# A change to a kernel

A Trainium2 kernel in raw Bass. Each change is traced through the code before it is run; then its result is given, and at the end why.

## The inputs

The reference program's inputs, by name, type and shape:

~~~text
x: float32 [32, 256, 256]
ctx_1024: float32 [32, 256, 256]
_lenS2: int32 [32]
mask_1x1xSxS2_ff0: float32 [1, 1, 256, 256]
g_xattn: float32 [2]
g_ffn: float32 [2]
L0_xattn_Wq: float32 [256, 256]
L0_xattn_Wk: float32 [256, 256]
L0_xattn_Wv: float32 [256, 256]
L0_xattn_Wd: float32 [256, 256]
L0_xattn_W1: float32 [256, 1024]
L0_xattn_b1: float32 [1024]
L0_xattn_W2: float32 [1024, 256]
L0_xattn_b2: float32 [256]
L0_xattn_g1: float32 [256]
L0_xattn_be1: float32 [256]
L0_xattn_g2: float32 [256]
L0_xattn_be2: float32 [256]
L0_ffn_clip_x: float32 [1]
L0_ffn_clip_down: float32 [1]
L0_ffn_w_gate: float32 [704, 256]
L0_ffn_w_up: float32 [704, 256]
L0_ffn_w_down: float32 [256, 704]
L1_xattn_Wq: float32 [256, 1024]
L1_xattn_Wk: float32 [256, 1024]
L1_xattn_Wv: float32 [256, 1024]
L1_xattn_Wo: float32 [1024, 256]
L1_ffn_w_gate: float32 [768, 256]
L1_ffn_w_up: float32 [768, 256]
L1_ffn_w_down: float32 [256, 768]
~~~

## The kernel

This version passes the check below. Parts that the changes do not touch are left out, as marked.

~~~python
import concourse.bass as bass
from concourse import mybir
from contextlib import ExitStack
F32 = mybir.dt.float32
F32R = mybir.dt.float32r
BF16 = mybir.dt.bfloat16
I8 = mybir.dt.int8
I16 = mybir.dt.int16
ALU = mybir.AluOpType
ACT = mybir.ActivationFunctionType
AX = mybir.AxisListType
P = 128
B, S, D = 32, 256, 256
TT = S // P
DT = D // P
H = 16
FF = 1024
FT = FF // P
EPS = 1e-5
LOWEST = -3.4028234e38
def raw(ap):
    return ap.bitcast(F32)
class Tiles:
# ... lines 24 to 26 left out
    def sb(self, name, shape, dt=F32):
        return self.ctx.enter_context(self.nc.sbuf_tensor(f"{self.prefix}_{name}", shape, dt))
    def ps(self, name, shape, dt=F32):
        return self.ctx.enter_context(self.nc.psum_tensor(f"{self.prefix}_{name}", shape, dt))
    def sem(self, name):
        self.sems.append(self.nc.alloc_semaphore(f"{self.prefix}_{name}"))
        return self.sems[-1]
    def loop_sem(self, name):
        self.primed.append(self.sem(name))
        return self.primed[-1]
    def prime(self):
        engines = (self.nc.sync, self.nc.scalar, self.nc.vector, self.nc.gpsimd, self.nc.tensor)
        for k, sem in enumerate(self.primed):
            engines[k % len(engines)].sem_inc(sem, 1)
# ... lines 41 to 50 left out
        last = nc.tensor.matmul(out, w_hi, x_hi, start=False, stop=stop and k == n - 1)
# ... lines 52 to 55 left out
    def on(self, off):
        return self.n is None or 0 <= self.n + off < self.count
# ... lines 58 to 62 left out
    def at(self, off=0):
        return lambda per, k: self.value(2 * per, (self.c + off) * per + k + 1)
    def alternate(self, off):
        return lambda k: self.value(16, (self.c + off) // 2 * 16 + k + 1)
    def par(self, off=0):
# ... lines 68 to 70 left out
def run_bodies(eng, body, first=-2, last=1, count=B):
# ... lines 72 to 78 left out
def run_unrolled(body, first, last, count=B):
    for n in range(first, count + last):
        body(Body(0, n, n, count))
def masked_attention(nc, prefix, x_in, ctx_in, x_out, xn_out, w, gates, g_xattn, g_ffn, all_absmax, ident, eps_tile, minus_half):
    gate, absmax = gates[:, 0:1], all_absmax[:, 0:1]
    DH = 16
    RT = 32
    HPT = P // DH
    ROWS = P // RT
    QT = H // HPT
    STEPS = H
    ZT = H // HPT
    EB, PB, SB, MB, RING = 4, 6, 4, 4, 12
    SC = 2
    LAG = 4
    granules = [(0, "H1", -2, 2), (1, "H2", -2, 0), (2, "H3", -2, 1), (3, "CT", 1, 2), (3, "Y", -2, 0), (4, "Y", -2, 0),
                (5, "XT", 1, 1), (6, "Y", -2, 0), (7, "O", -1, 2), (8, "Y", -2, 0), (9, "Q", 1, 1), (11, "K", 1, 0),
                (13, "X5", -1, 2), (14, "V", 1, 0), (15, "H0", -1, 1)]
# ... lines 97 to 99 left out
    for place, (_, m, _, _) in enumerate(granules):
        parts.setdefault(m, []).append(place)
    bank_of = {m: bank for _, m, _, bank in granules}
    outlets = [((s + 1) % STEPS, m, off - (s + 1) // STEPS)
               for s, m, off, _ in (granules[places[-1]] for places in parts.values())]
    with ExitStack() as outer:
        t = Tiles(nc, outer, prefix)
        split = lambda name, shape: (t.sb(name + "_hi", shape, F32R), t.sb(name + "_lo", shape, F32R))
# ... lines 108 to 114 stand in the diff
        with ExitStack() as inner:
            ti = Tiles(nc, inner, prefix + "w")
# ... lines 117 to 136 stand in the diff
                    sp.dma_start(gate_raw[:, 0:2], g_xattn.partition_broadcast(P)).then_inc(gate_loaded, 16)
# ... lines 138 to 155 stand in the diff
                                            pattern=[[-1, P]], channel_multiplier=1).then_inc(ident_done, 1)
                @block.scalar
                def _(act):
                    act.wait_ge(scaled, 1)
                    for n, name in enumerate(names):
                        act.wait_ge(loaded[name], 16)
                        nc.scalar.copy(dst[name][0][:], stage[name][:]).then_inc(hi_ready, 1)
                    act.wait_ge(gate_loaded, 32)
                    nc.scalar.activation(gates[:], gate_raw[:], ACT.Tanh)
                @block.vector
                def _(dve):
# ... lines 167 to 181 stand in the diff
        x, ctx, x_res = t.sb("x", [P, 2, TT, D]), t.sb("ctx", [P, 2, TT, D]), t.sb("x_res", [P, 2, TT, D])
        stats = t.sb("stats", [P, 4, TT, 6])
        mean_var = t.sb("mean_var", [P, 4, TT, 2])
        var_eps, rstd = t.sb("var_eps", [P, 4, TT]), t.sb("rstd", [P, 4, TT])
        mean_rstd, shift, zeros = t.sb("mean_rstd", [P, 4, TT]), t.sb("shift", [P, 4, TT]), t.sb("zeros", [P, TT])
        xn = t.sb("xn", [P, 3, TT, D])
        xT, cT, x5T = split("xT", [P, DT, S]), split("cT", [P, DT, S]), split("x5T", [P, DT, S])
# ... lines 189 to 199 left out
        hT = split("hT", [P, FT, S])
        tile_max = t.sb("tile_max", [P, 1])
        ps_scores = [t.ps(f"ps_scores{i}", [P, TT, S]) for i in range(SC)]
        ps_pT = [t.ps(f"ps_pT{i}", [P, TT, TT, P]) for i in range(2)]
        ps_z = t.ps("ps_z", [P, 512])
        ps_misc = [t.ps(f"ps_misc{i}", [P, 512]) for i in range(3)]
# ... lines 206 to 208 left out
        full, hi, done = ({m: t.loop_sem(f"{kind}_{m}") for m in parts} for kind in ("full", "hi", "done"))
# ... lines 210 to 224 left out
        def whole(m):
            return ps_misc[bank_of[m]][:, :].rearrange("p (j s) -> p j s", j=2)
        with nc.Block() as block:
# ... lines 228 to 249 left out
            def _(pe):
                def wait_for_bank(b, m):
# ... lines 252 to 258 left out
                    if users[j] == "O":
                        pe.wait_ge(x5_normal, b.at(off - back)(TT, TT))
                    else:
                        pe.wait_ge(done[users[j]], b.at(off - back)(1, 1))
                def transposes(out, src):
                    for d in range(DT):
                        for tt in range(TT):
                            last = nc.tensor.transpose(out[:, d * S + tt * P:d * S + (tt + 1) * P],
                                                       src[:, tt, d * P:(d + 1) * P], ident[:])
                    return last
                def project(out, wt, src, tile0):
                    for j in range(2):
                        c = slice((tile0 + j) * P, (tile0 + j + 1) * P)
                        last = matmul_split(nc, out[:, j * S:(j + 1) * S],
                                            [((wt[0][:, k, c], wt[1][:, k, c]), (src[0][:, k, :], src[1][:, k, :]))
                                             for k in range(DT)])
                    return last
# ... lines 276 to 285 stand in the diff
                    return matmul_split(nc, out[:, tt * D:(tt + 1) * D],
                                        [((src[0][:, k, c], src[1][:, k, c]), (wt[0][:, k, :], wt[1][:, k, :]))
                                         for k in range(tiles)])
                def granule(b, m, off, part, of):
                    if part == 0:
# ... lines 291 to 296 left out
                    elif m == "XT":
                        pe.wait_ge(xn_done, at(TT, TT))
                        last = transposes(out, xn[:, b.batch(off) % 3])
                    elif m == "X5":
                        pe.wait_ge(x5_done, at(1, 1))
                        last = transposes(out, x5)
                    elif m == "Q":
                        pe.wait_ge(done["XT"], at(1, 1))
                        last = project(out, wq, xT, 0)
                    elif m == "K":
                        pe.wait_ge(done["CT"], at(1, 1))
                        last = project(out, wk, cT, 0)
                    elif m == "V":
                        pe.wait_ge(done["CT"], at(1, 1))
                        for tt in range(TT):
                            last = token_rows(out, cT, wv, tt, DT)
# ... lines 313 to 316 left out
                    elif m[0] == "H":
                        pe.wait_ge(done["X5"], at(1, 1))
                        last = hidden(out, 2 * int(m[1]))
                    elif m == "Y":
                        tt, pair = part // 2, part % 2
                        c = slice(tt * P, (tt + 1) * P)
                        for g in (2 * pair, 2 * pair + 1):
                            pe.wait_ge(done[f"H{g}"], at(1, 1))
# ... lines 325 to 329 left out
                def pair_scores(b, s):
                    tile, half, row = s // HPT, s % HPT // ROWS, s % ROWS
                    if s == 0:
                        pe.wait_ge(done["Q"], b.at()(1, 1))
                        pe.wait_ge(done["K"], b.at()(1, 1))
                    pe.wait_ge(max_done, b.at()(2 * STEPS, 2 * (s - SC + 2)))
                    passes = [(1, 0), (0, 1), (0, 0)]
                    for qt in range(TT):
                        for n, (q_half, k_half) in enumerate(passes):
                            for j in range(2):
                                rows_j = slice((row + j) * RT, (row + j + 1) * RT)
                                ins = nc.tensor.matmul(ps_scores[(s + j) % SC][:, qt, :],
# ... lines 342 to 344 left out
                                if qt == TT - 1 and n == len(passes) - 1:
                                    ins.then_inc(scores_full, 1)
                def body(b):
                    for s in range(STEPS):
# ... lines 349 to 351 left out
                        if exists and r % HPT == HPT - 1:
                            z, off = r // HPT, -1 if s < LAG + 2 else 0
                            first = STEPS * b.n + s - LAG - 2 - (HPT - 1)
                            pe.wait_ge(pT_done, b.at()(STEPS, s - LAG - 2 + 1))
                            if z == 0:
                                pe.wait_ge(done["V"], b.at(off)(1, 1))
                            pe.wait_ge(z_done, b.at(off)(ZT, z))
                            for kt in range(TT):
                                for half in range(2):
                                    for row in range(ROWS):
                                        last = nc.tensor.matmul(
                                            ps_z[RT * row:RT * (row + 1), 0:S],
                                            v[:, b.par(off), kt, z * ROWS + row, 2 * half:2 * half + 2, :],
                                            pT[:, (first + half * ROWS + row) % RING, kt, :], start=kt == 0 and half == 0,
# ... lines 366 to 368 left out
                        if exists:
# ... lines 370 to 372 left out
                            for kt in range(TT):
                                for qt in range(TT):
                                    last = nc.tensor.transpose(ps_pT[r % 2][:, kt, qt, :],
                                                               probs[:, held, qt, kt * P:(kt + 1) * P], ident[:])
                            last.then_inc(pT_full, 1)
                        for place, (slot, m, off, _) in enumerate(granules):
                            if slot == s and b.on(off):
                                granule(b, m, off, parts[m].index(place), len(parts[m]))
                run_unrolled(body, -2, 2)
            @block.scalar
            def _(act):
# ... lines 384 to 394 stand in the diff
                                                       scale=own_half[:, half:half + 1])
                        ins.then_inc(hi[m], 1)
                    elif m == "Q":
                        act.wait_ge(scores_full, b.at(off - 1)(STEPS, 0))
                        nc.scalar.copy(qT[0][:, par, :, :], whole(m)).then_inc(hi[m], 1)
                    elif m == "XT":
                        act.wait_ge(full["Q"], at(1, 0))
                        nc.scalar.copy(xT[0][:, :, :], whole(m)).then_inc(hi[m], 1)
                    elif m == "CT":
                        act.wait_ge(full["K"], at(1, 0))
                        act.wait_ge(full["V"], at(1, 0))
                        nc.scalar.copy(cT[0][:, :, :], whole(m)).then_inc(hi[m], 1)
                    elif m == "X5":
                        act.wait_ge(full["H3"], at(1, 0))
                        nc.scalar.copy(x5T[0][:, :, :], whole(m)).then_inc(hi[m], 1)
# ... lines 410 to 414 left out
                def background(b, s):
                    if s == LN_Y[2] and b.on(-2):
                        normalize(b, -2, 2, y, y, y_normal)
                    if s == LN_O[2] and b.on(-1):
                        act.wait_ge(full["X5"], b.at(-1)(1, 0))
                        act.wait_ge(x5_b2_done, b.at(-1)(1, 0))
                        normalize(b, -1, 1, x5, ps_misc[bank_of["O"]][:, :].rearrange("p (t d) -> p t d", d=D), x5_normal)
# ... lines 422 to 430 left out
                def body(b):
                    for s in range(STEPS):
                        exists, r = step(b, s - LAG - 3)
                        if exists and r % HPT == HPT - 1:
                            z, off = r // HPT, -1 if s < LAG + 3 else 0
                            act.wait_ge(z_full, b.at(off)(ZT, z + 1))
                            if z == 0:
# ... lines 438 to 444 stand in the diff
                            head = STEPS * b.n + s - LAG
                            act.wait_ge(pT_full, b.at()(STEPS, s - LAG + 1))
                            if head >= RING and (head - RING) % HPT == 0:
                                act.wait_ge(z_full, (head - RING) // HPT + 2)
                            nc.scalar.copy(pT[:, head % RING], ps_pT[r % 2][:].rearrange("p k q c -> p k (q c)")).then_inc(pT_done, 1)
# ... lines 450 to 459 left out
            def _(dve):
# ... lines 461 to 469 left out
                def outlet(b, m, off):
                    at, par = b.at(off), b.par(off)
                    if m == "V":
                        dve.wait_ge(full[m], at(1, 1))
                        dve.wait_ge(z_full, b.at(off - 1)(ZT, 0))
# ... lines 475 to 486 stand in the diff
                        ins.then_inc(done[m], 1)
                    elif m == "Q":
                        nc.vector.tensor_tensor(qT[1][:, par, :, :], whole(m), raw(qT[0][:, par, :, :]),
                                                ALU.subtract).then_inc(done[m], 1)
                    else:
                        high, low = {"XT": xT, "CT": cT, "X5": x5T}[m]
                        nc.vector.tensor_tensor(low[:, :, :], whole(m), raw(high[:, :, :]), ALU.subtract).then_inc(done[m], 1)
                def background(b, s):
                    if s == LN_Y[0] and b.on(-2):
                        dve.wait_ge(full["Y"], b.at(-2)(1, 1))
                        dve.wait_ge(x5_b2_done, b.at(-2)(1, 1))
                        nc.vector.tensor_tensor(flat(y[:]), ps_misc[bank_of["Y"]][:, :], flat(x5_b2[:]), ALU.add).then_inc(done["Y"], 1)
                        dve.wait_ge(done["Y"], b.at(-2)(1, 1))
                        statistics(b, -2, 2, y)
                    if s == LN_O[0] and b.on(-1):
                        dve.wait_ge(full["O"], b.at(-1)(1, 1))
                        statistics(b, -1, 1, ps_misc[bank_of["O"]][:, :].rearrange("p (t d) -> p t d", d=D))
# ... lines 504 to 506 left out
                    if s == LN_OUT[0] and b.on(-3):
# ... lines 508 to 511 left out
                        nc.vector.scalar_tensor_tensor(flat(x_new[:, par]), flat(y[:]), gate, flat(x_res[:, par]),
                                                       ALU.mult, ALU.add).then_inc(x_new_done, 1)
# ... lines 514 to 534 left out
                def body(b):
                    for s in range(STEPS):
                        maximum(b, s)
                        exists, r = step(b, s - LAG - 3)
                        if exists and r % HPT == HPT - 1:
                            z, off = r // HPT, -1 if s < LAG + 3 else 0
                            dve.wait_ge(z_hi_done, b.at(off)(ZT, z + 1))
                            nc.vector.tensor_tensor(zT[1][:, z, :], ps_z[:, 0:S], raw(zT[0][:, z, :]),
                                                    ALU.subtract).then_inc(z_done, 1)
# ... lines 544 to 554 left out
            def _(pool):
                nc.gpsimd.memset(zeros[:], 0.0).then_inc(zeroed, 1)
                pool.wait_ge(zeroed, 2)
                def inverse_deviation(b, off, n):
                    pool.wait_ge(mean_var_done[n], b.at(off)(TT, TT))
                    nc.gpsimd.tensor_tensor(var_eps[:, n, :], mean_var[:, n, :, 1], eps_tile[:], ALU.add).then_inc(var_eps_done[n], 1)
# ... lines 561 to 565 left out
                    nc.gpsimd.tensor_tensor(shift[:, n, :], zeros[:], mean_rstd[:, n, :], ALU.subtract).then_inc(shift_done[n], 1)
                def body(b):
                    row = lambda n: rows[n][:].unsqueeze(1).broadcast_to([P, TT, D])
                    for s in range(STEPS):
# ... lines 570 to 582 left out
                        if s == ADD_BE2 and b.on(-3):
                            pool.wait_ge(y_step, b.at(-3)(1, 1))
                            nc.gpsimd.tensor_tensor(y[:], y[:], row("be2"), ALU.add).then_inc(y_done, 1)
                        if s == BE1_XN and b.on(1):
                            pool.wait_ge(full["XT"], b.at(1)(1, 1))
                            held = xn[:, b.batch(1) % 3]
                            nc.gpsimd.tensor_tensor(held, held, row("be1"), ALU.add).then_inc(xn_be1_done, 1)
# ... lines 590 to 592 left out
                        if s == ADD_XN and b.on(-1):
                            pool.wait_ge(x5_step, b.at(-1)(1, 1))
                            pool.wait_ge(xn_be1_done, b.at(-1)(1, 1))
                            nc.gpsimd.tensor_tensor(x5[:], x5[:], xn[:, b.batch(-1) % 3], ALU.add).then_inc(x5_done, 1)
                        if s == ADD_B2 and b.on(-1):
                            pool.wait_ge(x5_done, b.at(-1)(1, 1))
                            pool.wait_ge(done["Y"], b.at(-1)(1, 0))
                            nc.gpsimd.tensor_tensor(x5_b2[:], x5[:], row("b2"), ALU.add).then_inc(x5_b2_done, 1)
                run_unrolled(body, -2, 3)
def wide_attention(nc, prefix, x_in, ctx_in, x_out, xn_out, w, gate, absmax, ident, eps_tile, minus_half):
    DH = 64
    QT = H * DH // P
    VG = H * DH // 512
    STEPS = H
# ... lines 607 to 609 left out
    SC = 4
# ... lines 611 to 615 left out
    for place, (_, m, _, _) in enumerate(granules):
# ... lines 617 to 621 left out
    with ExitStack() as outer:
# ... lines 623 to 626 left out
        with ExitStack() as inner:
            ti = Tiles(nc, inner, prefix + "w")
            names = ["Wq", "Wk", "Wv", "Wo"]
            stage = {n: ti.sb("stage_" + n, [P, QT, D] if n == "Wo" else [P, DT, H * DH]) for n in names}
            loaded = {n: ti.sem("loaded_" + n) for n in names}
            hi_ready, scaled = ti.sem("hi_ready"), ti.sem("scaled")
            with nc.Block() as block:
                @block.sync
                def _(sp):
                    for n in names:
                        sp.dma_start(stage[n][:], w[n].rearrange("(k p) n -> p k n", p=P)).then_inc(loaded[n], 16)
                @block.vector
                def _(dve):
                    dve.wait_ge(loaded["Wq"], 16)
                    nc.vector.tensor_scalar(stage["Wq"][:], stage["Wq"][:], DH ** -0.5, None, ALU.mult).then_inc(scaled, 1)
                    dve.wait_ge(scaled, 1)
                    for n, (name, dst) in enumerate([("Wq", wq), ("Wk", wk), ("Wv", wv), ("Wo", wo)]):
                        dve.wait_ge(loaded[name], 16)
                        nc.vector.tensor_copy(dst[0][:], stage[name][:]).then_inc(hi_ready, 1)
                        dve.wait_ge(hi_ready, n + 1)
                        nc.vector.tensor_tensor(dst[1][:], stage[name][:], raw(dst[0][:]), ALU.subtract)
# ... lines 648 to 670 left out
        full, hi, done = ({m: t.loop_sem(f"{kind}_{m}") for m in parts} for kind in ("full", "hi", "done"))
# ... lines 672 to 684 left out
        with nc.Block() as block:
# ... lines 686 to 707 left out
            def _(pe):
                def wait_for_bank(b, m):
# ... lines 710 to 716 left out
                    pe.wait_ge(done[users[j]], b.at(off - back)(1, 1))
# ... lines 718 to 730 left out
                def granule(b, m, off, part, of):
# ... lines 732 to 741 left out
                    elif m[0] == "Q":
                        pe.wait_ge(done["XT"], at(1, 1))
                        last = project(out, wq, xT, 2 * int(m[1]))
                    elif m[0] == "K":
                        pe.wait_ge(done["CT"], at(1, 1))
                        last = project(out, wk, cT, 2 * int(m[1]))
                    elif m[0] == "V":
                        pe.wait_ge(done["CT"], at(1, 1))
# ... lines 750 to 761 left out
                def pair_scores(b, s):
                    pair = s // 2
                    if pair % 2 == 0:
                        pe.wait_ge(done[f"Q{pair // 2}"], b.at()(1, 1))
                        pe.wait_ge(done[f"K{pair // 2}"], b.at()(1, 1))
                    pe.wait_ge(scores_free, b.at()(STEPS, s - SC + 2))
                    passes = [(1, 0), (0, 1), (0, 0)]
                    for qt in range(TT):
                        for n, (q_half, k_half) in enumerate(passes):
                            for j in range(2):
                                rows = slice(j * DH, (j + 1) * DH)
                                ins = nc.tensor.matmul(ps_scores[(s + j) % SC][:, qt, :],
                                                       qT[q_half][rows, pair, qt * P:(qt + 1) * P], kT[k_half][rows, pair, :],
                                                       start=n == 0, stop=n == len(passes) - 1)
                                if qt == TT - 1 and n == len(passes) - 1:
                                    ins.then_inc(scores_full, 1)
                def body(b):
                    for s in range(STEPS):
# ... lines 780 to 782 left out
                        if exists and r % 4 == 3:
                            zp, off = r // 4, -1 if s < 5 else 0
                            pe.wait_ge(pT_done, b.at()(STEPS, s - 5 + 1))
                            if zp == 0:
                                for m in done:
                                    if m[0] == "V":
                                        pe.wait_ge(done[m], b.at(off)(1, 1))
# ... lines 790 to 817 left out
            def whole(m):
                return ps_misc[bank_of[m]][:, :].rearrange("p (j s) -> p j s", j=2)
            @block.scalar
            def _(act):
                def outlet(b, m, off):
# ... lines 823 to 831 left out
                    nc.scalar.copy(destination(m, 0), whole(m)).then_inc(hi[m], 1)
                def body(b):
                    for s in range(STEPS):
# ... lines 835 to 845 left out
                        if exists and r % 4 == 3:
                            zp, off = r // 4, -1 if s < 6 else 0
                            act.wait_ge(z_full, b.at(off)(ZP, zp + 1))
                            if zp == 0:
                                act.wait_ge(full["O"], b.at(off)(1, -1))
# ... lines 851 to 862 left out
            def _(dve):
# ... lines 864 to 872 left out
                def normalize(b, off, n, dst, src, ready):
                    dve.wait_ge(rstd_done[n], b.at(off)(1, 1))
                    for tt in range(TT):
                        nc.vector.tensor_scalar(dst[:, tt, :], src[:, tt, :], mean_var[:, n, tt, 0:1],
                                                rstd[:, n, tt:tt + 1], ALU.subtract, ALU.mult).then_inc(ready, 1)
                    dve.wait_ge(ready, b.at(off)(TT, TT))
                def outlet(b, m, off):
                    at = b.at(off)
                    if m[0] == "V":
# ... lines 882 to 884 left out
                        nc.vector.tensor_copy(v[:, b.par(off), tt, g * 512:(g + 1) * 512],
                                              ps_misc[bank_of[m]][:, :]).then_inc(done[m], 1)
# ... lines 887 to 902 left out
                        nc.vector.scalar_tensor_tensor(flat(x_new[:, par]), ps_misc[bank_of["O"]][:, :], gate,
                                                       flat(x_res[:, par]), ALU.mult, ALU.add).then_inc(x_new_done, 1)
                        dve.wait_ge(x_new_done, at(1, 1))
                        dve.sem_inc(done["O"], 1)
# ... lines 907 to 924 left out
                def body(b):
                    for s in range(STEPS):
# ... lines 927 to 939 left out
                        if exists and r % 4 == 3:
                            zp, off = r // 4, -1 if s < 6 else 0
                            tiles = slice(2 * zp, 2 * zp + 2)
# ... lines 943 to 975 left out
def global_scale(nc, prefix, absmax_col, qmax, scale, inverse, ident, clip=None, least=1e-12):
# ... lines 977 to 984 left out
            def _(pe):
                nc.tensor.transpose(ps_row[:], absmax_col.broadcast_to([P, P]), ident[:]).then_inc(spread, 1)
            if clip is not None:
                @block.sync
                def _(sp):
                    sp.dma_start(clip_raw[:], clip.partition_broadcast(P)).then_inc(clip_loaded, 16)
                @block.scalar
                def _(act):
                    act.wait_ge(clip_loaded, 16)
                    nc.scalar.activation(clip_sigmoid[:], clip_raw[:], ACT.Sigmoid).then_inc(clip_done, 1)
            @block.vector
            def _(dve):
                link = linker(dve, chain)
                dve.wait_ge(spread, 1)
                link(nc.vector.tensor_reduce(everywhere[:], ps_row[:], axis=AX.X, op=ALU.max))
                if clip is not None:
                    dve.wait_ge(clip_done, 1)
                    link(nc.vector.tensor_tensor(everywhere[:], everywhere[:], clip_sigmoid[:], ALU.mult))
                link(nc.vector.tensor_scalar(scale, everywhere[:], 1.0 / qmax, least, ALU.mult, ALU.max))
                nc.vector.reciprocal(inverse, scale)
def ffn0(nc, x_in, xn_in, x_out, w, gate, absmax, scales, ident):
    I = 704
    IT = 6
    REST = I - (IT - 1) * P
    CH = 512
    CT = CH // P
# ... lines 1011 to 1014 left out
    with ExitStack() as outer:
# ... lines 1016 to 1021 left out
        with ExitStack() as inner:
            ti = Tiles(nc, inner, "f0w")
            stage = {"gate": ti.sb("stage_gate", [P, IT, D]), "up": ti.sb("stage_up", [P, IT, D]),
# ... lines 1025 to 1029 left out
            ones = ti.sb("ones", [P, P])
            diag = ti.sb("diag", [P, DT, P])
            ps = [ti.ps(f"ps{i}", [P, 8, P], BF16) for i in range(2)]
            ps_row = ti.ps("ps_row", [P, DT, P])
            loaded = {n: ti.sem("loaded_" + n) for n in stage}
# ... lines 1035 to 1038 left out
                def _(sp):
                    for n in ("gate", "up"):
                        sp.dma_start(stage[n][:, 0:IT - 1, :],
                                     w[n][0:(IT - 1) * P, :].rearrange("(t p) h -> p t h", p=P)).then_inc(loaded[n], 16)
                        sp.dma_start(stage[n][0:REST, IT - 1, :], w[n][(IT - 1) * P:I, :]).then_inc(loaded[n], 16)
                    sp.dma_start(stage["down"][:, :, 0:I], w["down"].rearrange("(t p) i -> p t i", p=P)).then_inc(loaded["down"], 16)
# ... lines 1045 to 1084 left out
                def _(act):
                    def widened(n):
                        act.wait_ge(ints_done, widen.index(n) + 1)
                        nc.scalar.copy(bf[n][:], ints[n][:]).then_inc(ready, 1)
                    widen = list(stage)
                    for m, (n, k) in enumerate(blocks):
                        if k == 0:
                            widened(n)
                        act.wait_ge(full, m + 1)
                        dst = wdT[:, :, k * P:(k + 1) * P] if n == "down" else wT[n][:, k, :].rearrange("p (j q) -> p j q", q=P)
                        nc.scalar.copy(dst, ps[m % 2][:, 0:IT, :]).then_inc(evacuated, 1)
        h = t.sb("h", [P, IT, B * S])
        with ExitStack() as inner:
# ... lines 1098 to 1111 left out
            tiles = xn_in.rearrange("b (t p) d -> (b t) p d", p=P).rearrange("(c t) p d -> c p t d", t=CT)
# ... lines 1113 to 1118 left out
                def _(sp):
                    for n in range(NC):
                        if n >= 1:
                            sp.wait_ge(x8_done, n)
                        sp.dma_start(xn[:], tiles[n]).then_inc(xn_loaded, 16)
# ... lines 1124 to 1184 left out
                def _(pool):
                    for k in range(2, IT * NC, 3):
                        n, j = k // IT, k % IT
                        pool.wait_ge(silu_done, k + 1)
                        pool.wait_ge(up_copied, pool_tiles(k))
                        nc.gpsimd.tensor_tensor(h[:, j, tok(n)], h[:, j, tok(n)], silu[:, k % SR, :], ALU.mult).then_inc(h_pool_done, 1)
# ... lines 1191 to 1232 left out
        with ExitStack() as inner:
# ... lines 1234 to 1238 left out
            ps = [ti.ps(f"ps{i}", [P, TT, D]) for i in range(2)]
# ... lines 1240 to 1246 left out
                def _(sp):
                    for n in range(2):
                        sp.dma_start(x_old[:, n], x_tiles[n]).then_inc(x_loaded[n], 16)
                    for n in range(B):
                        sp.wait_ge(x_new_done, n + 1)
                        sp.dma_start(out_tiles[n], x_new[:, n % 2]).then_inc(x_stored[n % 2], 16)
                        if n + 2 < B:
                            sp.dma_start(x_old[:, n % 2], x_tiles[n + 2]).then_inc(x_loaded[n % 2], 16)
                    for k in range(2):
                        sp.wait_ge(x_stored[k], 16 * (B // 2))
                @block.scalar
                def _(act):
                    for n in range(B):
                        act.wait_ge(h8_done, n + 1)
                        if n >= 2:
                            act.wait_ge(full, n - 1)
                        nc.scalar.copy(hb[:, n % 2], h8[:, n % 2]).then_inc(hb_done, 1)
                @block.tensor
                def _(pe):
                    for n in range(B):
                        pe.wait_ge(hb_done, n + 1)
                        if n >= 2:
                            pe.wait_ge(y_done, n - 1)
                        for tt in range(TT):
                            for j in range(IT):
                                last = nc.tensor.matmul(ps[n % 2][:, tt, :], hb[:, n % 2, j, tt * P:(tt + 1) * P], wdT[:, j, :],
                                                        start=j == 0, stop=j == IT - 1)
                        last.then_inc(full, 1)
# ... lines 1275 to 1295 left out
def split_ffn1_weights(nc, w, gate_T, up_dram, down_dram, xn_max, sx, inv_sx, ident):
# ... lines 1297 to 1299 left out
    rows = {"gate": 6, "up": 6, "down": DT}
    with ExitStack() as ctx:
        t = Tiles(nc, ctx, "f1w")
        stage = {n: t.sb("stage_" + n, [P, rows[n], 6 * D // rows[n]]) for n in names}
# ... lines 1304 to 1308 left out
            halves[n] = [t.sb(f"{n}_{half}", shape, F32R)[:] for half in ("hi", "lo")]
        everywhere = t.sb("everywhere", [P, 1])
        ps = [t.ps(f"ps{i}", [P, 4, P]) for i in range(4)]
        ps_row = t.ps("ps_row", [P, P])
        loaded = {n: t.sem("loaded_" + n) for n in names}
        spread, chain, inv_done, scaled, ints_done, deq_done, full, hi_done, lo_done, stored = (t.sem(x) for x in (
# ... lines 1315 to 1318 left out
        with nc.Block() as block:
            @block.sync
            def _(sp):
                for n in names:
                    sp.dma_start(stage[n][:], w[n].rearrange("(t p) n -> p t n", p=P)).then_inc(loaded[n], 16)
                for k, (n, dram) in enumerate((("up", up_dram), ("down", down_dram))):
                    sp.wait_ge(lo_done, 3 * (k + 1))
                    for half in range(2):
                        sp.dma_start(dram[half], raw(halves[n][half])).then_inc(stored, 16)
                sp.wait_ge(stored, 64)
            @block.gpsimd
            def _(pool):
                for k, n in enumerate(names):
                    wide = lambda a: a[:, k, :].unsqueeze(2).broadcast_to([P, NBL, BLOCK])
                    pool.wait_ge(inv_done, k + 1)
                    nc.gpsimd.tensor_tensor(by_block(stage[n]), by_block(stage[n]), wide(inv), ALU.mult).then_inc(scaled, 1)
            @block.vector
            def _(dve):
# ... lines 1337 to 1349 left out
                for m in range(9):
                    dve.wait_ge(hi_done, m + 1)
                    hi, lo = halves[names[m // 3]]
# ... lines 1353 to 1358 left out
            def _(pe):
                nc.tensor.transpose(ps_row[:], xn_max.broadcast_to([P, P]), ident[:]).then_inc(spread, 1)
                for m in range(9):
                    n = names[m // 3]
                    blocks = [(r, c) for c in range(6 * D // rows[n] // P) for r in range(rows[n])]
                    pe.wait_ge(deq_done, m // 3 + 1)
                    if m >= 4:
                        pe.wait_ge(lo_done, m - 3)
                    for j in range(4):
                        r, c = blocks[4 * (m % 3) + j]
                        last = nc.tensor.transpose(ps[m % 4][:, j, :], deq[n][:, r, c * P:(c + 1) * P], ident[:])
                    last.then_inc(full, 1)
            @block.scalar
            def _(act):
                for m in range(9):
                    act.wait_ge(full, m + 1)
                    nc.scalar.copy(quarter(halves[names[m // 3]][0], m % 3), ps[m % 4][:]).then_inc(hi_done, 1)
def ffn1(nc, x_in, xn_in, x_out, w, up_dram, down_dram, xT_dram, gate, absmax, scales, ident):
    I = 768
    IT = I // P
# ... lines 1379 to 1387 left out
    with ExitStack() as outer:
# ... lines 1389 to 1395 left out
        with ExitStack() as gate_ctx:
# ... lines 1397 to 1406 left out
            tiles = xn_in.rearrange("b (t p) d -> b p t d", p=P)
            with nc.Block() as block:
                @block.sync
                def _(sp):
                    for n in range(2):
                        sp.dma_start(xn[:, n], tiles[n]).then_inc(xn_loaded[n], 16)
                    for n in range(B):
                        if n + 2 < B:
                            sp.wait_ge(xT_full, n + 1)
                            sp.dma_start(xn[:, n % 2], tiles[n + 2]).then_inc(xn_loaded[n % 2], 16)
                        sp.wait_ge(xT_lo_done, n + 1)
                        for half in range(2):
                            sp.dma_start(xT_dram[n, half], raw(xT[half][:, n % 2])).then_inc(xT_stored[n % 2], 16)
                    for k in range(2):
                        sp.wait_ge(xT_stored[k], 32 * (B // 2))
# ... lines 1422 to 1440 left out
                def _(act):
                    for n in range(-1, B):
                        if n + 1 < B:
                            act.wait_ge(xT_full, n + 2)
                            if n >= 1:
                                act.wait_ge(full, n)
                                act.wait_ge(xT_stored[(n + 1) % 2], 32 * ((n + 1) // 2))
                            nc.scalar.copy(xT[0][:, (n + 1) % 2], ps_x[:]).then_inc(xT_hi_done, 1)
                        if n >= 0:
                            act.wait_ge(full, n + 1)
                            nc.scalar.activation(big[:, :, tok(n)], ps_g[n % 2][:], ACT.Copy, bias=0.0, scale=sx).then_inc(out_done, 1)
# ... lines 1452 to 1500 left out
                    def _(sp):
                        for half in range(2):
                            sp.dma_start(raw(by_input[half]), up_dram[half]).then_inc(wT_loaded, 16)
                        for n in range(B):
                            if n >= 2:
                                sp.wait_ge(full, n - 1)
                            for half in range(2):
                                sp.dma_start(raw(xT[half][:, n % 2]), xT_dram[n, half]).then_inc(xT_loaded[n % 2], 16)
                    @block.tensor
                    def _(pe):
                        pe.wait_ge(wT_loaded, 32)
                        for n in range(B):
                            pe.wait_ge(xT_loaded[n % 2], 32 * (n // 2 + 1))
                            if n >= 2:
                                pe.wait_ge(u_max_done, n - 1)
                            product(ps_u[n % 2], by_input, xT[0][:, n % 2], xT[1][:, n % 2]).then_inc(full, 1)
# ... lines 1517 to 1589 left out
                    def _(sp):
                        for n in range(B):
                            if n >= 2:
                                sp.wait_ge(full, n - 1)
                            for half in range(2):
                                sp.dma_start(raw(xT[half][:, n % 2]), xT_dram[n, half]).then_inc(xT_loaded[n % 2], 16)
                    @block.tensor
                    def _(pe):
                        for n in range(B):
                            pe.wait_ge(xT_loaded[n % 2], 32 * (n // 2 + 1))
                            if n >= 2:
                                pe.wait_ge(u16_done, 2 * (n - 1))
                            product(ps_u[n % 2], by_input, xT[0][:, n % 2], xT[1][:, n % 2]).then_inc(full, 1)
                    @block.scalar
                    def _(act):
                        act.wait_ge(steps_done, 3)
                        for q in range(2 * B):
                            if q >= 3:
                                act.wait_ge(out_done, q - 2)
                            nc.scalar.activation(a16[:, q % 3], part(q), ACT.Copy, bias=0.0, scale=a_step).then_inc(a16_done, 1)
                            act.wait_ge(full, q // 2 + 1)
                            nc.scalar.activation(u16[:, q % 3], ps_u[q // 2 % 2][:, tiles_of(q), :], ACT.Copy, bias=0.0,
                                                 scale=u_step).then_inc(u16_done, 1)
# ... lines 1613 to 1647 left out
        with ExitStack() as ctx:
# ... lines 1649 to 1653 left out
            ps = [t.ps(f"ps{k}", [P, 512]) for k in range(4)]
# ... lines 1655 to 1691 left out
                def _(pe):
                    pe.wait_ge(wT_loaded, 32)
                    for m in range(NT):
                        pe.wait_ge(o_lo_done, m + 1)
                        if m >= 4:
                            pe.wait_ge(x_new_done, m - 3)
                        matmul_split(nc, ps[m % 4][:, 0:D], [((o_hi[:, m % 2, k, :], o_lo[:, m % 2, k, :]), (by_hidden[0][:, k, :], by_hidden[1][:, k, :]))
                                                             for k in range(IT)]).then_inc(full, 1)
# ... lines 1700 to 1716 left out
def program(nc, a, out, stop=9):
# ... lines 1718 to 1720 left out
    with ExitStack() as ctx:
        t = Tiles(nc, ctx, "c")
        ident = t.sb("ident", [P, P])
# ... lines 1724 to 1766 left out
~~~

## The check

Each version is built for the chip and then run in the instruction-level simulator with its race detector on. The run must end, and the outputs must be finite and agree with the reference within bounds. A version can fail by a data race, a semaphore race, a deadlock, NaN or inf, wrong values, a read of memory that it has not written, or a refusal by the build. The simulator fills memory that was never written with NaN and refuses most reads of bytes that still belong to an earlier tile. The race detector takes semaphore waits and drains, with what follows from them, as order. Queue order serves between TensorE's matmuls and transposes, except in the row-tile case below; on another engine it does not order a compute instruction's write after an earlier compute instruction's read, whatever the distance. It also counts as data races, when nothing orders them, two engines on one PSUM bank and 32-partition quadrant, reads included; two matmuls from different row tiles of one tiling mode into one bank and quadrant; and two Pool instructions in which different Q7 cores both read or both write the same 16 partitions, the cores being counted from each operand's start partition. A wait on an engine's compute instruction covers its earlier compute instructions. Most reads of SBUF or PSUM bytes last written under another tensor's name are refused, padding included.

## Change 1, to the kernel above

~~~diff
--- before.py
+++ after.py
@@ -108,7 +108,7 @@
         wq, wk, wv, wo = (split(name, [P, DT, D]) for name in ("wq", "wk", "wv", "wo"))
         w1, w2 = split("w1", [P, DT, FF]), split("w2", [P, FT, D])
         minus_mask = t.sb("minus_mask", [P, TT, S])
-        b1_rows, ones = t.sb("b1_rows", [P, FF], F32R), t.sb("ones", [P, S], F32R)
+        b1_minus = t.sb("b1_minus", [P, FT])
         rows = {n: t.sb(n, [P, D]) for n in ("b2", "g1", "be1", "g2", "be2")}
         own_half = t.sb("own_half", [P, 2])
         v = t.sb("v", [P, 2, TT, H // 2, 4, DH])
@@ -117,20 +117,20 @@
             names = ["Wq", "Wk", "Wv", "Wo", "W1", "W2"]
             dst = {"Wq": wq, "Wk": wk, "Wv": wv, "Wo": wo, "W1": w1, "W2": w2}
             stage = {n: ti.sb("stage_" + n, [P, FT, D] if n == "W2" else [P, DT, FF] if n == "W1" else [P, DT, D]) for n in names}
-            stage_b1, b1_lo = ti.sb("stage_b1", [P, FF]), ti.sb("b1_lo", [P, FF], F32R)
+            b1_cols = ti.sb("b1_cols", [P, FT])
+            ps_b = ti.ps("ps_b", [P, 512])
             gate_raw = ti.sb("gate_raw", [P, 4])
             zeroed, ident_done, gate_loaded = ti.sem("zeroed"), ti.sem("ident_done"), ti.sem("gate_loaded")
             loaded = {n: ti.sem("loaded_" + n) for n in names}
-            (rows_loaded, mask_loaded, b1_loaded, b1_zeroed, b1_hi_ready, b1_lo_ready, b1_lo_placed, hi_ready, scaled) = (
-                ti.sem(x) for x in ("rows_loaded", "mask_loaded", "b1_loaded", "b1_zeroed", "b1_hi_ready", "b1_lo_ready",
-                                    "b1_lo_placed", "hi_ready", "scaled"))
+            rows_loaded, mask_loaded, b1_loaded, b1_full, hi_ready, scaled = (
+                ti.sem(x) for x in ("rows_loaded", "mask_loaded", "b1_loaded", "b1_full", "hi_ready", "scaled"))
             with nc.Block() as block:
                 @block.sync
                 def _(sp):
                     def load(n):
                         sp.dma_start(stage[n][:], w[n].rearrange("(k p) n -> p k n", p=P)).then_inc(loaded[n], 16)
                     load("Wq")
-                    sp.dma_start(stage_b1[0:1, :], w["b1"].unsqueeze(0)).then_inc(b1_loaded, 16)
+                    sp.dma_start(b1_cols[:], w["b1"].rearrange("(k p) -> p k", p=P)).then_inc(b1_loaded, 16)
                     sp.dma_start(minus_mask[:], w["mask"].rearrange("a b (t p) k -> p (a b t) k", p=P)).then_inc(mask_loaded, 16)
                     for n in names[1:]:
                         load(n)
@@ -138,18 +138,21 @@
                     sp.dma_start(gate_raw[:, 2:4], g_ffn.partition_broadcast(P)).then_inc(gate_loaded, 16)
                     for n in rows:
                         sp.dma_start(rows[n][:], w[n].partition_broadcast(P)).then_inc(rows_loaded, 16)
-                    sp.wait_ge(b1_lo_ready, 1)
-                    sp.dma_start(raw(b1_rows[1:2, :]), raw(b1_lo[0:1, :])).then_inc(b1_lo_placed, 16)
                     sp.wait_ge(rows_loaded, 16 * len(rows))
-                    sp.wait_ge(b1_lo_placed, 16)
+                @block.tensor
+                def _(pe):
+                    pe.wait_ge(b1_loaded, 16)
+                    pe.wait_ge(loaded["W2"], 16)
+                    for k in range(FT):
+                        last = nc.tensor.matmul(ps_b[:, 0:D], b1_cols[:, k:k + 1].broadcast_to([P, P]), stage["W2"][:, k, :],
+                                                start=k == 0, stop=k == FT - 1)
+                    last.then_inc(b1_full, 1)
                 @block.gpsimd
                 def _(pool):
                     nc.gpsimd.memset(ident[:], 0.0).then_inc(zeroed, 1)
                     nc.gpsimd.memset(eps_tile[:], EPS)
                     nc.gpsimd.memset(minus_half[:], -0.5)
                     nc.gpsimd.memset(all_absmax[:], 0.0)
-                    nc.gpsimd.memset(raw(b1_rows[:]), 0.0).then_inc(b1_zeroed, 1)
-                    nc.gpsimd.memset(raw(ones[:]), 1.0)
                     nc.gpsimd.memset(v[:], 0.0)
                     pool.wait_ge(zeroed, 1)
                     nc.gpsimd.affine_select(out=ident[:], in_=ident[:], compare_op=ALU.not_equal, fill=1.0, base=0,
@@ -167,15 +170,15 @@
                     dve.wait_ge(loaded["Wq"], 16)
                     nc.vector.tensor_scalar(stage["Wq"][:], stage["Wq"][:], -DH ** -0.5, None, ALU.mult).then_inc(scaled, 1)
                     dve.wait_ge(b1_loaded, 16)
-                    dve.wait_ge(b1_zeroed, 1)
-                    nc.vector.tensor_copy(b1_rows[0:1, :], stage_b1[0:1, :]).then_inc(b1_hi_ready, 1)
-                    dve.wait_ge(b1_hi_ready, 1)
-                    nc.vector.tensor_tensor(b1_lo[0:1, :], stage_b1[0:1, :], raw(b1_rows[0:1, :]), ALU.subtract).then_inc(b1_lo_ready, 1)
+                    nc.vector.tensor_scalar(b1_minus[:], b1_cols[:], -1.0, None, ALU.mult)
                     dve.wait_ge(mask_loaded, 16)
                     nc.vector.tensor_scalar(minus_mask[:], minus_mask[:], -1.0, None, ALU.mult)
                     for n, name in enumerate(names):
                         dve.wait_ge(hi_ready, n + 1)
                         nc.vector.tensor_tensor(dst[name][1][:], stage[name][:], raw(dst[name][0][:]), ALU.subtract)
+                    dve.wait_ge(rows_loaded, 16 * len(rows))
+                    dve.wait_ge(b1_full, 1)
+                    nc.vector.tensor_tensor(rows["b2"][:], ps_b[:, 0:D], rows["b2"][:], ALU.add)
                     dve.wait_ge(ident_done, 1)
                     nc.vector.tensor_reduce(own_half[:], ident[:].rearrange("p (r a d) -> p a r d", r=ROWS, a=2), axis=AX.XY,
                                             op=ALU.add)
@@ -276,10 +279,9 @@
                 def hidden(out, tile0):
                     for j in range(2):
                         c = slice((tile0 + j) * P, (tile0 + j + 1) * P)
-                        nc.tensor.matmul(out[:, j * S:(j + 1) * S], b1_rows[:, c], ones[:, :], start=True, stop=False)
                         last = matmul_split(nc, out[:, j * S:(j + 1) * S],
                                             [((w1[0][:, k, c], w1[1][:, k, c]), (x5T[0][:, k, :], x5T[1][:, k, :]))
-                                             for k in range(DT)], start=False)
+                                             for k in range(DT)])
                     return last
                 def token_rows(out, src, wt, tt, tiles):
                     c = slice(tt * P, (tt + 1) * P)
@@ -384,11 +386,7 @@
                 def outlet(b, m, off):
                     at, par = b.at(off), b.par(off)
                     act.wait_ge(full[m], at(1, 1))
-                    if m[0] == "H":
-                        g = int(m[1])
-                        act.wait_ge(full["Y"], at(1, 0))
-                        nc.scalar.activation(hT[0][:, 2 * g:2 * g + 2, :], whole(m), ACT.Relu).then_inc(hi[m], 1)
-                    elif m == "K":
+                    if m == "K":
                         act.wait_ge(scores_full, b.at(off - 1)(STEPS, 0))
                         for half in range(2):
                             ins = nc.scalar.activation(k_blocks[0][:, par, :, half, :], whole(m), ACT.Copy, bias=0.0,
@@ -438,7 +436,7 @@
                                 act.wait_ge(full["O"], b.at(off)(1, 0))
                             nc.scalar.copy(zT[0][:, z, :], ps_z[:, 0:S]).then_inc(z_hi_done, 1)
                         for slot, m, off in outlets:
-                            if slot == s and b.on(off) and m not in ("V", "O", "Y"):
+                            if slot == s and b.on(off) and m not in ("V", "O", "Y", "H0", "H1", "H2", "H3"):
                                 outlet(b, m, off)
                         exists, r = step(b, s - LAG)
                         if exists:
@@ -475,12 +473,21 @@
                         nc.vector.tensor_copy(v[:, par, :, :, 0:4:3, :].rearrange("p t m h d -> p (t m) h d"),
                                               ps_misc[bank_of[m]][:, :].rearrange("p (m h d) -> p m h d", h=2, d=DH)).then_inc(done[m], 1)
                         return
+                    if m[0] == "H":
+                        first = 2 * int(m[1])
+                        dve.wait_ge(full[m], at(1, 1))
+                        dve.wait_ge(full["Y"], at(1, 0))
+                        for j in range(2):
+                            nc.vector.tensor_scalar(hT[0][:, first + j, :], whole(m)[:, j], b1_minus[:, first + j:first + j + 1], None,
+                                                    ALU.max).then_inc(hi[m], 1)
+                        dve.wait_ge(hi[m], at(2, 2))
+                        for j in range(2):
+                            ins = nc.vector.scalar_tensor_tensor(hT[1][:, first + j, :], whole(m)[:, j], b1_minus[:, first + j:first + j + 1],
+                                                                 raw(hT[0][:, first + j, :]), ALU.max, ALU.subtract)
+                        ins.then_inc(done[m], 1)
+                        return
                     dve.wait_ge(hi[m], at(1, 1))
-                    if m[0] == "H":
-                        tiles = slice(2 * int(m[1]), 2 * int(m[1]) + 2)
-                        nc.vector.scalar_tensor_tensor(hT[1][:, tiles, :], whole(m), 0.0, raw(hT[0][:, tiles, :]), ALU.max,
-                                                       ALU.subtract).then_inc(done[m], 1)
-                    elif m == "K":
+                    if m == "K":
                         for half in range(2):
                             ins = nc.vector.scalar_tensor_tensor(k_blocks[1][:, par, :, half, :], whole(m), own_half[:, half:half + 1],
                                                                  raw(k_blocks[0][:, par, :, half, :]), ALU.mult, ALU.subtract)
~~~

### Trace

1. Hunks in order.
 - Hunk 1: `b1_rows` and `ones` go; `b1_minus` [128, 8] F32 arrives.
 - Hunk 2: `stage_b1`, `b1_lo` and five semaphores go; `b1_cols` [128, 8], PSUM `ps_b` [128, 512] and `b1_full` arrive; the b1 load becomes a [128, 8] gather.
 - Hunk 3: the `b1_lo` placement DMA and two memsets go; a tensor block with 8 matmuls arrives.
 - Hunk 4: vector setup computes `b1_minus` and adds `ps_b` into `rows["b2"]`.
 - Hunk 5: `hidden` loses its bias matmul and `start=False`.
 - Hunks 6 and 7: ScalarE no longer handles H0 to H3.
 - Hunk 8: VectorE writes both halves of `hT` and increments `hi[m]` twice.

2. Is the algebra the same? Before, h = relu(u + b1). Now h' = max(u, -b1), and h' + b1 = relu(u + b1). The missing term in Y is the sum over f of b1[f]·W2[f, :]. Matmul k has stationary `b1_cols[:, k:k+1].broadcast_to([P, P])` and moving `stage["W2"][:, k, :]`. By the Trainium skill's TensorE page the product is `lhsT.T @ rhs`, so every output row m holds the sum over p of b1[128k+p]·W2[128k+p, n]. Accumulating k = 0..7 gives the wanted row on all 128 partitions. `b1_cols` is loaded `"(k p) -> p k"` and W2 `"(k p) n -> p k n"`, so the indices agree. The term reaches Y through `x5_b2 = x5 + row("b2")` and `flat(y) = Y + x5_b2`, once per token. `stage["W2"]` is unscaled; only Wq is.

3. Does each bias column meet its tile? `hidden(out, 2*int(m[1]))` takes w1 columns `(tile0 + j) * P`, so half j of the bank is hidden tile `first + j`, with hidden unit 128(first+j)+p on partition p. The scalar is `b1_minus[:, first + j:first + j + 1]`. For H3, first = 6 and the tiles are 6 and 7, the last of FT = 8. In range.

4. Operands. The load has 1024 four-byte runs, far below 65,535 per engine; the DMA page gives a strided last dim as slow, not illegal. The stationary operand is fp32 with a column step of 0; the moving one is 256 fp32 columns, and the output 1 KiB of one bank. VectorE's `rows["b2"]` add has one PSUM tensor and one SBUF tensor. The H `tensor_scalar` reads PSUM plus a [128, 1] fp32 scalar. The `scalar_tensor_tensor` has `whole(m)[:, j]` in PSUM and `raw(hT[0])` in SBUF, so only one PSUM tensor, with pointer scalars not counted. All start at partition 0. F32R outputs from VectorE already stand in `nc.vector.tensor_copy(dst[0][:], ...)`, followed by the same kind of raw subtract.

5. Setup order. PE waits `b1_loaded` 16 and `loaded["W2"]` 16, each from one DMA. `b1_full` sits on the eighth matmul, and matmuls complete in program order, so VectorE's read at `b1_full` 1 sees the full sum. `rows_loaded` is waited at 16·5 = 80, the total, so no partial count can meet it. `b1_minus` is written after `b1_loaded`; `b1_cols` is only read by PE and VectorE after the load. ScalarE's copy of `stage["W2"]` is another read. Can these block? The DMAs depend on none of the new waits; PE depends on DMAs alone. The removed `b1_lo_ready`, `b1_lo_placed`, `b1_zeroed` and `b1_hi_ready` waits go together with their increments.

6. PSUM space: later tensors use 2 + 2 + 1 + 3 = 8 banks, but they are allocated after the `inner` context that owns `ps_b` has closed. Within the setup only `ps_b` is printed. Could stale `ps_b` data be read later? The later users begin with starting matmuls or transposes into what they read: for instance `ps_scores` is written on all columns per `qt` with `passes` before scores are signalled. SBUF shrinks.

7. `hidden` without the bias matmul: is the group started? `matmul_split` is called without `start` in `project` and `token_rows`, whose outputs have no earlier matmul, so the default opens the group; its signature is left out. For j = 0 then j = 1 in one bank, group 0 is finished before group 1 clears the bits. Nothing of group 0 is accumulated afterwards.

8. Semaphore values. `at(off)` gives (c+off)·per + k + 1, the last 1 being the prime. For batch 0, the two increments bring `hi[H]` from 1 to 3; `at(2, 2)` asks 0 + 2 + 1 = 3. Batch 1: 5 against 2 + 2 + 1 = 5. Batch 31: 1 + 64 = 65 against 62 + 3 = 65. `done[H]` still rises once per outlet, on the second `scalar_tensor_tensor`, and PE's `at(1, 1)` asks c+off+2, which is 2 for batch 0. The printed ScalarE code no longer increments `hi[H]`.

9. Same-engine RAW on VectorE: `hT[0]` is written by the two `tensor_scalar`, and the second pair reads it only after `dve.wait_ge(hi[m], at(2, 2))`. The j = 1 completion covers j = 0. Ordered by a semaphore, as the Vector page requires.

10. WAR on `hT` across batches. Batch n's write of `hT[0]` follows PE's reads and VectorE's own read in batch n-1. `dve.wait_ge(full["Y"], at(1, 0))` asks for Y of batch n-1 complete. That Y waited on `done[f"H{g}"]`, whose increment sits on the last VectorE reader and covers the earlier one. So PE's reads of both halves, and VectorE's old read of `hT[0]`, are ordered before the new writes. `hT[1]` gets the same cover.

11. Banks. H1 uses bank 2, H2 bank 0, H3 and H0 bank 1. VectorE reads after `full[m]`; PE's next write into the bank waits `done` of the previous user, raised after both pairs of reads. ScalarE no longer touches an H bank during H, so one reader fewer can collide.

12. Did ScalarE's removed waits order something else? Its printed accesses carry their own waits: X5 has `full["H3"]`, zT has `full["O"]`, normalize O has `full["X5"]` and `x5_b2_done`, pT has `z_full`. On VectorE's side, knowledge of ScalarE through `hi[H]` is gone; the y write still waits `full["Y"]` and `x5_b2_done`. The body of `statistics` is left out; nothing printed leans on the lost edge.

13. Deadlock? Outlet H0 falls at slot 0 with offset -2 and waits for Y of the previous batch, whose last part is at slot 8 of the previous iteration. H1 to H3 follow at slots 1 to 3; Y's third and fourth parts, needing H2 and H3, are at slots 6 and 8. VectorE formerly waited on `hi`, which itself followed these same two waits, so no new edge closes a cycle.

14. Weighing: no fault was found. The riskiest access is VectorE's overwrite of `hT[0]`, now a same-engine write after reads; `dve.wait_ge(full["Y"], at(1, 0))` closes it through `done`. What remains open is a hidden order through ScalarE and the builder's view of the strided b1 load. The forecast is a pass.

Verdict before the run: it passes the check (chance of passing: 82 in 100).

### Result

The version was refused by the build.

~~~text
ValueError: Your last dimension for in_L0_xattn_b1 ap.ap=[[1, 128], [128, 8]] isn't contiguous! This results in O(n) DMAs for 1 element each. Fix or silence with `dma_start(..., allow_slow_non_contiguous=True)` or `with nc.allow_non_contiguous_dma(reason=...)`, which add [1, 1] padding
  line 1772, in kernel: program(nc, args, out)
  line 1735, in program: masked_attention(nc, "a0", a["x"], a["ctx_1024"], x1, xn1,
  line 128, in masked_attention: @block.sync
  line 133, in _: sp.dma_start(b1_cols[:], w["b1"].rearrange("(k p) -> p k", p=P)).then_inc(b1_loaded, 16)
~~~

## Trying a fix

The message refuses the access pattern of `w["b1"].rearrange("(k p) -> p k", p=P)`: [[1, 128], [128, 8]] steps one element over 128 partitions, then 128 elements between the 8 values of a partition. The last dimension is strided, so all 1024 values are runs of one element. Hunk 2 set this off when it replaced the contiguous one-row load. Step 4 counted those runs and called them slow but legal; the builder refuses them. Hidden unit 128k+p must still reach partition p, column k, because W1's tiles and `stage["W2"]` use that order. A repair therefore loads 8 contiguous rows of 128 and turns them on chip, with the identity as moving operand, before either use. Setting the flag would only step round the refusal. The other printed loads keep their innermost dimension contiguous.

~~~diff
--- before.py
+++ after.py
@@ -118,11 +118,12 @@
             dst = {"Wq": wq, "Wk": wk, "Wv": wv, "Wo": wo, "W1": w1, "W2": w2}
             stage = {n: ti.sb("stage_" + n, [P, FT, D] if n == "W2" else [P, DT, FF] if n == "W1" else [P, DT, D]) for n in names}
-            b1_cols = ti.sb("b1_cols", [P, FT])
+            b1_cols, b1_stage = ti.sb("b1_cols", [P, FT]), ti.sb("b1_stage", [FT, P])
             ps_b = ti.ps("ps_b", [P, 512])
             gate_raw = ti.sb("gate_raw", [P, 4])
             zeroed, ident_done, gate_loaded = ti.sem("zeroed"), ti.sem("ident_done"), ti.sem("gate_loaded")
             loaded = {n: ti.sem("loaded_" + n) for n in names}
-            rows_loaded, mask_loaded, b1_loaded, b1_full, hi_ready, scaled = (
-                ti.sem(x) for x in ("rows_loaded", "mask_loaded", "b1_loaded", "b1_full", "hi_ready", "scaled"))
+            rows_loaded, mask_loaded, b1_loaded, b1_turned, b1_placed, b1_full, hi_ready, scaled = (
+                ti.sem(x) for x in ("rows_loaded", "mask_loaded", "b1_loaded", "b1_turned", "b1_placed", "b1_full",
+                                    "hi_ready", "scaled"))
             with nc.Block() as block:
                 @block.sync
@@ -131,5 +132,5 @@
                         sp.dma_start(stage[n][:], w[n].rearrange("(k p) n -> p k n", p=P)).then_inc(loaded[n], 16)
                     load("Wq")
-                    sp.dma_start(b1_cols[:], w["b1"].rearrange("(k p) -> p k", p=P)).then_inc(b1_loaded, 16)
+                    sp.dma_start(b1_stage[:], w["b1"].rearrange("(k p) -> k p", p=P)).then_inc(b1_loaded, 16)
                     sp.dma_start(minus_mask[:], w["mask"].rearrange("a b (t p) k -> p (a b t) k", p=P)).then_inc(mask_loaded, 16)
                     for n in names[1:]:
@@ -143,4 +144,7 @@
                 def _(pe):
                     pe.wait_ge(b1_loaded, 16)
+                    pe.wait_ge(ident_done, 1)
+                    nc.tensor.matmul(ps_b[:, D:D + FT], b1_stage[:], ident[0:FT, 0:FT], start=True, stop=True).then_inc(b1_turned, 1)
+                    pe.wait_ge(b1_placed, 1)
                     pe.wait_ge(loaded["W2"], 16)
                     for k in range(FT):
@@ -170,6 +174,7 @@
                     dve.wait_ge(loaded["Wq"], 16)
                     nc.vector.tensor_scalar(stage["Wq"][:], stage["Wq"][:], -DH ** -0.5, None, ALU.mult).then_inc(scaled, 1)
-                    dve.wait_ge(b1_loaded, 16)
-                    nc.vector.tensor_scalar(b1_minus[:], b1_cols[:], -1.0, None, ALU.mult)
+                    dve.wait_ge(b1_turned, 1)
+                    nc.vector.tensor_scalar(b1_minus[:], ps_b[:, D:D + FT], -1.0, None, ALU.mult)
+                    nc.vector.tensor_copy(b1_cols[:], ps_b[:, D:D + FT]).then_inc(b1_placed, 1)
                     dve.wait_ge(mask_loaded, 16)
                     nc.vector.tensor_scalar(minus_mask[:], minus_mask[:], -1.0, None, ALU.mult)
~~~

The load now has eight contiguous 512-byte rows. The small matmul gives `b1_stage.T` in columns 256 to 263 of `ps_b`. `b1_turned` orders VectorE's reads; `b1_placed` on the later read holds PE off the shared bank and orders its read of `b1_cols`. PE waits only for a DMA and Pool first, so no cycle forms. The added SBUF is 544 bytes per partition with `b1_cols`, below the 8 KiB removed. Faults behind the build refusal, such as an order through left-out lines, remain the main risk. Chance of passing: 80 in 100.

The patched version passed the check.

The run confirms that the build accepts the row load and that the turned b1 passes the whole check; the patched version was not run on a chip. The patch cures the fault for the check: the strided pattern is gone, and no permission is used. It gives up a direct load into `b1_cols`: the W2 products now also wait for `ident_done` and for VectorE's copy through `b1_placed`. No other printed load needs the same repair.

## Why change 1 failed

The deciding rule comes from the message: in a raw Bass kernel like this one, a DMA whose last dimension is not contiguous, as the message puts it, is refused unless one of the two permissions it names is given. The Trainium skill's DMA page says that such a pattern lowers to one descriptor per element, and it advises making the last dimension contiguous. Before the change, `w["b1"].unsqueeze(0)` kept all 1024 values adjacent in one row, so the builder had nothing to refuse.

On a chip. The build refuses this version, so no program exists and nothing reaches a chip.

The trace in hindsight. Step 4 met the fault and closed it wrongly: "the DMA page gives a strided last dim as slow, not illegal." The descriptor limit and the chip's legality were tested; that the builder would accept the pattern was assumed. Step 14 left "the builder's view of the strided b1 load" open and still forecast a pass.

The printed code gave the sign. In the setup's printed loads the last dimension stays contiguous: `"(k p) n -> p k n"` keeps n last, and the mask load keeps k last. Only the new one puts a stepped index last, and it carries no permission. The check lists a refusal by the build as a way to fail.

Two smaller slips do not bear on the result. Step 1 counts five semaphores removed in hunk 2; four go: `b1_zeroed`, `b1_hi_ready`, `b1_lo_ready` and `b1_lo_placed`. Step 13 says that Y's third and fourth parts need H2 and H3, at slots 6 and 8; by `tt, pair = part // 2, part % 2` it is the second and fourth parts, at slots 4 and 8. H3's outlet at slot 3 still comes before both.

To carry over. When a change adds or rewrites a DMA, write out its access pattern and see that the last dimension is contiguous, as the message puts it; a rearrangement such as `"(k p) -> p k"` of a vector is not, and in a raw Bass kernel like this one the builder refuses it without an explicit permission.
